# A change to a kernel

A Trainium2 kernel in raw Bass. Each change is traced through the code before it is run; then its result is given, and at the end why.

## The inputs

From the reference program:

~~~python
kernel_name = 'mk_xattn_ffn_d2_seqx_r8_96eee0'
~~~

The reference program's inputs, by name, type and shape:

~~~text
x: float32 [8, 256, 128]
ctx_1024: float32 [8, 256, 128]
itok_BxS_8_8191: int32 [8, 256]
itok_BxS2_1_8191: int32 [8, 256]
mask_BxSxS2_if1: int32 [8, 256, 256]
L0_xattn_wq_w: float32 [128, 128]
L0_xattn_wq_b: float32 [128]
L0_xattn_wk_w: float32 [128, 128]
L0_xattn_wk_b: float32 [128]
L0_xattn_wv_w: float32 [128, 128]
L0_xattn_wv_b: float32 [128]
L0_xattn_wo_w: float32 [128, 128]
L0_xattn_wo_b: float32 [128]
L0_ffn_Wg: float32 [128, 8]
L0_ffn_bg: float32 [8]
L0_ffn_W1: float32 [8, 128, 512]
L0_ffn_b1: float32 [8, 512]
L0_ffn_W2: float32 [8, 512, 128]
L0_ffn_b2: float32 [8, 128]
L1_xattn_W_q: float32 [128, 128]
L1_xattn_W_k: float32 [128, 128]
L1_xattn_W_v: float32 [128, 128]
L1_xattn_W_o: float32 [128, 128]
L1_ffn_W_fc: float32 [512, 128]
L1_ffn_W_proj: float32 [128, 512]
~~~

## The kernel

This version passes the check below. Parts that the changes do not touch are left out, as marked.

~~~python
from contextlib import ExitStack
import numpy as np
import concourse.bass as bass
from concourse import mybir
F32 = mybir.dt.float32
F16 = mybir.dt.float16
BF16 = mybir.dt.bfloat16
I32 = mybir.dt.int32
U32 = mybir.dt.uint32
ALU = mybir.AluOpType
ACT = mybir.ActivationFunctionType
AX = mybir.AxisListType
P = 128
B, S, D, H = 8, 256, 128, 16
DH = D // H
QT = S // P
NT = B * QT
HG = 4
NG = H // HG
NE, HID = 8, 512
# ... lines 21 to 24 left out
W_CHUNK = W_BLOCKS // B
SLOT_TILES = NT + NE - 1
QK = 16.0
SC = QK * QK
MROW = 64.0
WS = 64.0
XT_BUFS, X_BUFS, H_BUFS, HF_BUFS, Y_BUFS = 4, 3, 4, 3, 3
PARTS = 3
KB = 32
KS = KB // 4
NBUF = 3
MASKED = -1e30
def constants():
    eye = np.eye(P, dtype=np.float32)
    before = np.triu(np.ones((P, P), np.float32), 1)
    rows = np.zeros((P, 3), np.float32)
    for r in range(P):
        rows[r, 0] = MROW if r % 4 == 3 and r % KB // 4 < PARTS else 0.0
        rows[r, 1] = MROW if r < KB and PARTS <= r % KS < 2 * PARTS else 0.0
# ... lines 44 to 55 stand in the diff
    names = ["ctx_loaded", "norm_own", "xvar", "xrstd", "xn_ready", "xnT_done", "xnT_copied",
             "q_done", "q_copied", "k_done", "k_copied", "v_done", "v_copied", "q_hi", "q_lo",
             "k_hi", "k_lo", "k_rep", "q_tile", "p1_done", "max_done", "m_parts", "own",
             "mT_done", "mT_copied", "m_rows", "p2_done", "exp_done", "pv_done", "o_copied", "ot_done",
             "ot_norm", "o_rc", "aT_done", "aT_copied", "op_done", "x_added"]
    ly = {n: sem(f"L{index}_{n}") for n in names}
    ly.update(index=index, bias=index == 0, position=index == 1)
    if ly["position"]:
        ly["k_pos"] = sem(f"L{index}_k_pos")
    else:
        ly["x_biased"] = sem(f"L{index}_x_biased")
        ly["vb_turned"], ly["ob_made"] = sem(f"L{index}_vb_turned"), sem(f"L{index}_ob_made")
    return ly
def build(nc, t, out):
    with ExitStack() as ctx:
        def sb(name, shape, dt=F32):
            return ctx.enter_context(nc.sbuf_tensor(name, shape, dt))
        def psum(name, shape, dt=F32):
            return ctx.enter_context(nc.psum_tensor(name, shape, dt))
        def sem(name):
            return ctx.enter_context(nc.semaphore(name))
        X = sb("X", [P, NT + QT, D])
# ... lines 78 to 80 left out
        W = {}
# ... lines 82 to 89 left out
        xn = [sb(f"xn{i}", [P, QT, D]) for i in range(2)]
# ... lines 91 to 103 left out
        q_const = sb("q_const", [KB, NG, S], F16)
# ... lines 105 to 107 left out
        mparts = [sb(f"mparts{i}", [P, 2, QT, HG, KS, 2], F16) for i in range(2)]
        mT = [sb(f"mT{i}", [2 * KB, S], F16) for i in range(2)]
        Pt = [sb(f"Pt{i}", [P, HG, QT * S]) for i in range(NG)]
        Osb = [sb(f"Osb{i}", [P, NG, S]) for i in range(2)]
        rc = sb("rc", [P, QT, H])
        rsum = sb("rsum", [P, QT, H])
        attn = sb("attn", [P, QT, D])
        aT = sb("aT", [P, S])
        S1 = [psum(f"S1_{i}", [P, QT, S]) for i in range(2)]
        S2 = [psum(f"S2_{i}", [P, 2, QT, S]) for i in range(2)]
        M = [psum(f"M{i}", [P, 512]) for i in range(2)]
        M16 = [m[:, :].bitcast(F16) for m in M]
        O_BANK = (1, 0, 1, 1)
        pos_i = sb("pos_i", [P, S], I32)
        pos_f = sb("pos_f", [P, S])
        slope = sb("slope", [P, 1])
        pos_r = sb("pos_r", [P, S])
# ... lines 125 to 141 stand in the diff
        b1c = sb("b1c", [P, HC, NE])
        braw = sb("braw", [P, NE * D // P])
        brest = sb("brest", [P, NE * D // P])
        bparts = sb("bparts", [P, PARTS, NE * D // P], F16)
        b2rows = sb("b2rows", [P, NE * D], F16)
        ones16 = sb("ones16", [P, P], F16)
        wg = sb("wg", [P, NE])
        bg = sb("bg", [P, NE])
# ... lines 150 to 156 stand in the diff
        t1 = sb("t1", [P, NT, NE])
        t2 = sb("t2", [P, NT, NE])
        first = sb("first", [P, NT])
        gate = sb("gate", [P, NT])
# ... lines 161 to 164 left out
        cnt_i = sb("cnt_i", [P, NE], I32)
        cnt_s = sb("cnt_s", [P, NE], I32)
        ntile = sb("ntile", [P, NE])
        tend = sb("tend", [P, NE])
        tstart = sb("tstart", [P, NE])
        slotf = sb("slotf", [P, NT])
        slot = sb("slot", [P, NT], I32)
# ... lines 172 to 179 stand in the diff
        mv_all = sb("mv_all", [P, NT, 2])
        ve_all = sb("ve_all", [P, NT])
        rstd_all = sb("rstd_all", [P, NT])
        xt = [sb(f"xt{i}", [P, D]) for i in range(XT_BUFS)]
        x_t = [sb(f"x_t{i}", [P, P]) for i in range(X_BUFS)]
        w1_t = [sb(f"w1_t{i}", [P, HC, P]) for i in range(X_BUFS)]
        hf = [sb(f"hf{i}", [P, HID]) for i in range(HF_BUFS)]
# ... lines 187 to 195 stand in the diff
        wpr = sb("wpr", [P, HC, D])
        hr, h2 = ([Pt[n][:, 2 * i:2 * i + 2, :].rearrange("p a (k n) -> p (a k) n", k=QT) for i in range(2)]
                  for n in range(2))
        mem = [Pt[2 + i][:, :, :].rearrange("p i (k n) -> p (i k) n", n=S) for i in range(2)]
        spike = [sb(f"spike{i}", [P, STEPS, S], F16) for i in range(2)]
# ... lines 201 to 203 left out
        fin = [sb(f"fin{i}", [P, QT, D]) for i in range(2)]
        ff = {n: sem(f"ff_{n}") for n in ("norm_own", "var", "rstd", "xn", "xT", "xTc", "h", "relu", "sq", "y",
                                          "yc", "mem", "above", "spike", "count", "out", "stored0", "stored1")}
        block = ctx.enter_context(nc.Block())
        def slots_loop(eng, slot_fn):
            for s in range(-3, B + 1):
# ... lines 210 to 212 left out
        def exists(s, d):
            return s is None or 0 <= s + d < B
        def attention_on_tensor(pe, ly, masked, ffn=None):
            def rows_of(h):
                return slice(KB * (h % HG), KB * (h % HG) + KB)
            def p1(b, h, q):
                mm = pe.matmul(S1[h % 2][:, q, :], Qt[b % NBUF][rows_of(h), h // HG, q * P:(q + 1) * P],
                               Kt[b % NBUF][rows_of(h), h // HG, :], start=True, stop=not masked)
                if masked:
                    mm = pe.matmul(S1[h % 2][:, q, :], eye_bf[:, :], mask_bias[:, b * QT + q, :], start=False, stop=True)
                return mm
            def p2(b, pair, hh, k):
                h = 2 * (pair ^ 1) + hh
                mm = pe.matmul(S2[pair % 2][:, hh, k, :], Kt[b % NBUF][rows_of(h), h // HG, k * P:(k + 1) * P],
                               Qt[b % NBUF][rows_of(h), h // HG, :], start=True, stop=not masked)
                for q in range(QT if masked else 0):
                    mm = pe.matmul(S2[pair % 2][:, hh, k, q * P:(q + 1) * P],
# ... lines 230 to 257 left out
            def pv(b, par, g):
# ... lines 259 to 261 left out
                for k in range(QT):
                    for i in range(HG):
                        mm = pe.matmul(M[O_BANK[g]][32 * i:32 * i + 32, 0:S], Vt[par][:, k, HG * g + i, :],
                                       Pt[g][:, i, k * S:(k + 1) * S], start=(k == 0), stop=(k == QT - 1))
                mm.then_inc(ly["pv_done"], 1)
            def m_turn(b, par, half, bank):
                pe.wait_ge(ly["m_parts"], 2 * b + half + 1)
                for q in range(QT):
                    mm = pe.transpose(M16[bank][0:2 * KB, q * P:(q + 1) * P],
                                      mparts[par][:, half, q, :, :, :].rearrange("p i k g -> p (i k g)"), eye16[:, :])
                mm.then_inc(ly["mT_done"], 1)
            def slot_fn(b, par, s):
                new, nxt, cur, old, older = (exists(s, d) for d in (2, 1, 0, -1, -2))
                par1 = 1 - par
                if s == -1 and ly["bias"]:
                    pe.wait_ge(loaded_x, 16 * N_LOADS_X)
                    pe.matmul(M[1][:, 0:D], vb[:, :], W["o", 0][:, :], start=True, stop=True).then_inc(ly["vb_turned"], 1)
# ... lines 279 to 281 left out
                if ffn and s == B:
                    pe.wait_ge(ly["exp_done"], 8 * B - 1)
# ... lines 284 to 290 left out
                if new:
# ... lines 292 to 302 left out
                    for q in range(QT):
                        mm = pe.transpose(M[0][:, q * P:(q + 1) * P], xn[par][:, q, :], eye[:, :])
                    mm.then_inc(ly["xnT_done"], 1)
# ... lines 306 to 328 left out
                if nxt:
# ... lines 330 to 333 left out
                    for k in range(QT):
                        mm = pe.matmul(M[0][:, k * D:(k + 1) * D], ctxT[par1][:, k * P:(k + 1) * P],
                                       W["v", ly["index"]][:, :], start=True, stop=True)
                    mm.then_inc(ly["v_done"], 1)
                if old:
                    pe.wait_ge(ly["o_copied"], 4 * b + 1 if cur else 4 * b)
                    used = eye[:, :].rearrange("p (i r) -> p i r", r=32)[:, :, 0:DH + 1]
                    for q in range(QT):
                        for g in range(NG):
                            n = (q * NG + g) * HG * (DH + 1)
                            mm = pe.matmul(M[1][:, n:n + HG * (DH + 1)], Osb[par1][:, g, q * P:(q + 1) * P], used,
                                           start=True, stop=True)
                    mm.then_inc(ly["ot_done"], 1)
                gate = s == B and ly["bias"]
# ... lines 348 to 362 left out
                if old:
                    pe.wait_ge(ly["ot_norm"], b)
                    for q in range(QT):
                        mm = pe.transpose(M[1][:, q * P:(q + 1) * P], attn[:, q, :], eye[:, :])
                    mm.then_inc(ly["aT_done"], 1)
# ... lines 368 to 370 left out
                if old:
# ... lines 372 to 376 left out
                    for q in range(QT):
                        mm = pe.matmul(M[0][:, q * D:(q + 1) * D], aT[:, q * P:(q + 1) * P], W["o", ly["index"]][:, :],
                                       start=True, stop=True)
                    mm.then_inc(ly["op_done"], 1)
# ... lines 381 to 403 left out
        def attention_on_scalar(act, ly, ffn=None):
            def o_copy(b, par, g):
                act.wait_ge(ly["pv_done"], 4 * b + g + 1)
                act.activation(Osb[par][:, g, :], M[O_BANK[g]][:, 0:S], ACT.Identity,
                               bias=rows[:, 2:3] if ly["position"] else 0.0).then_inc(ly["o_copied"], 1)
            def slot_fn(b, par, s):
                new, nxt, cur, old, older = (exists(s, d) for d in (2, 1, 0, -1, -2))
                def exp(i):
                    if not cur:
                        return
                    if i % 2 == 0 and old:
                        act.wait_ge(ly["pv_done"], 4 * b - 3 + i // 2)
                    act.wait_ge(ly["p2_done"], 8 * b + i + 1)
                    j = 1 - i % 2
                    act.activation(Pt[i // 2][:, 2 * j:2 * j + 2, :].rearrange("p a n -> p (a n)"),
                                   S2[i % 2][:, :, :, :].rearrange("p a k n -> p (a k n)"), ACT.Exp,
                                   scale=1.0 / SC).then_inc(ly["exp_done"], 1)
# ... lines 421 to 438 left out
                if new:
# ... lines 440 to 442 left out
                    act.activation(qf[:, :], M[0][:, 0:S], ACT.Identity, bias=qkbs[:, 0:1] if ly["bias"] else 0.0,
                                   scale=QK / float(np.sqrt(DH))).then_inc(ly["q_copied"], 1)
# ... lines 445 to 464 left out
                gate = s == B and ly["bias"]
# ... lines 466 to 481 left out
        def norm_stats(v, b, own, var, applied=None):
            for q in range(QT):
                i = v.bn_stats(st6[:, q, :], X[:, b * QT + q, :])
            i.then_inc(own, 1)
            v.wait_ge(own, 2 * b + 1)
# ... lines 487 to 491 left out
            i.then_inc(own, 1)
            v.wait_ge(own, 2 * b + 2)
            v.tensor_scalar(ve[:, :], mv[:, :, 1], EPS, None, ALU.add).then_inc(var, 1)
# ... lines 495 to 511 left out
        def attention_on_vector(v, ly, ffn=None):
# ... lines 513 to 525 left out
            def o_norm(b):
# ... lines 527 to 532 left out
                v.tensor_tensor(attn[:, :, :].rearrange("p q (h d) -> p (q h) d", d=DH), ot[:, :, 0:DH],
                                rc[:, :, :].rearrange("p q h -> p (q h)").unsqueeze(2).to_broadcast([P, QT * H, DH]),
                                ALU.mult).then_inc(ly["ot_norm"], 1)
# ... lines 536 to 539 left out
            def slot_fn(b, par, s):
# ... lines 541 to 552 left out
                if s == -2 and ly["position"]:
                    v.wait_ge(moe["gathered1"], 16 * QT)
# ... lines 555 to 557 left out
                if s == -1 and ly["bias"]:
                    v.wait_ge(ly["vb_turned"], 1)
                    v.tensor_tensor(ob[:, :], ob[:, :], M[1][:, 0:D], ALU.add).then_inc(ly["ob_made"], 1)
# ... lines 561 to 563 left out
                if nxt:
# ... lines 565 to 567 left out
                    if old:
                        v.wait_ge(ly["pv_done"], 4 * b)
# ... lines 570 to 573 left out
                if gathering:
                    v.wait_ge(moe["gathered"], 16 * (NT - 2 * QT))
# ... lines 576 to 582 left out
                if s == B and ly["bias"]:
                    v.wait_ge(ly["pv_done"], NG * B - 1)
# ... lines 585 to 592 left out
                if old:
# ... lines 594 to 597 left out
                    v.tensor_tensor(x, M[0][:, 0:S], x, ALU.add).then_inc(ly["x_added"], 1)
            slots_loop(v, slot_fn)
        def key_rests_on_gpsimd(pool, ly, b, nxt):
# ... lines 601 to 603 left out
            pool.tensor_tensor(k_lo[:, :], kf[:, :], k_hi[:, :], ALU.subtract).then_inc(ly["k_lo"], 1)
        def attention_on_gpsimd(pool, ly):
            def parts(b, par, half):
                own = nm[par][:, half, :, :, :].rearrange("p q i g -> p (q i) g")
# ... lines 608 to 613 left out
                pool.tensor_scalar(rest, own, 1.0 / MROW, 0.0, ALU.mult, ALU.add).then_inc(ly["own"], 1)
                pool.wait_ge(ly["own"], base + 1)
                pool.tensor_copy(part[0], rest).then_inc(ly["own"], 1)
                pool.wait_ge(ly["own"], base + 2)
                pool.tensor_tensor(rest, rest, part[0], ALU.subtract).then_inc(ly["own"], 1)
                pool.wait_ge(ly["own"], base + 3)
                pool.tensor_copy(part[1], rest).then_inc(ly["own"], 1)
                pool.wait_ge(ly["own"], base + 4)
                pool.tensor_tensor(part[2], rest, part[1], ALU.subtract).then_inc(ly["m_parts"], 1)
            def slot_fn(b, par, s):
# ... lines 624 to 634 left out
                if new:
# ... lines 636 to 638 left out
                    pool.tensor_tensor(q_lo[par][:, :], qf[:, :], q_hi[par][:, :], ALU.subtract).then_inc(ly["q_lo"], 1)
# ... lines 640 to 644 left out
                        norm_root(pool, b + 3, ly["xvar"], ly["xrstd"])
                        norm_apply_on_gpsimd(pool, ly, b + 3, nxt, 1 - par)
                if nxt and ly["bias"]:
                    pool.wait_ge(ly["ob_made"], 1)
                    pool.tensor_tensor(X[:, (b + 1) * QT:(b + 2) * QT, :], X[:, (b + 1) * QT:(b + 2) * QT, :],
# ... lines 650 to 655 stand in the diff
              .then_inc(moe["weights"], 16)
        def context_on_sync(sp, ly, b, par):
            sp.dma_start(ctxT[par][:, :], t["ctxT"][:, b + 2, :]).then_inc(ly["ctx_loaded"], 16)
        def keys_on_sync(sp, ly, b, nxt):
            sp.wait_ge(ly["k_lo"], b + 3)
# ... lines 661 to 664 left out
            tile = Kt[(b + 2) % NBUF]
# ... lines 666 to 674 left out
        def attention_on_sync(sp, ly, late):
            def rows_of_maximum(b, half):
# ... lines 677 to 679 left out
                sp.dma_start(Qt[b % NBUF][3:P:4, 2 * half:2 * half + 2, :], mT[half][:, :]).then_inc(ly["m_rows"], 16)
            def slot_fn(b, par, s):
# ... lines 682 to 701 left out
                if s in (-1, 0, 1):
                    for dst, src in late[s + 1::3]:
                        sp.dma_start(dst, src).then_inc(loaded_late, 16)
# ... lines 705 to 709 left out
        GATE_AHEAD = B - 2
        def gate_stats(v, start, end):
            v.wait_ge(ly[0]["x_added"], end // QT)
# ... lines 713 to 715 left out
        def gate_variances(v, start, end):
# ... lines 717 to 722 left out
            v.tensor_scalar(ve_all[:, start:end], mv_all[:, start:end, 1], EPS, None, ALU.add).then_inc(moe["var"], 1)
        def gate_norms(v, start, end):
            v.wait_ge(moe["rstd"], 2 if start else 1)
            for b in range(start, end):
# ... lines 727 to 729 left out
                ii.then_inc(moe["xn"], 1)
        def gate_on_vector(v):
# ... lines 732 to 734 left out
            v.wait_ge(loaded_late, 16 * N_LATE)
            v.wait_ge(moe["gm"], B)
            v.tensor_tensor(logit[:, :, :], S1[0][:, 0, 0:NT * NE].rearrange("p (t e) -> p t e", e=NE),
                            bg[:, :].unsqueeze(1).to_broadcast([P, NT, NE]), ALU.add).then_inc(moe["logit"], 1)
# ... lines 739 to 744 left out
        def gate_products(pe, start, end):
            if start == 0:
                pe.wait_ge(loaded_late, 16 * N_LATE)
                pe.wait_ge(ly[0]["max_done"], H * B)
            for b in range(start, end):
                if b < B:
                    pe.wait_ge(moe["xn"], b + 1)
                    if b >= 2:
                        pe.wait_ge(moe["xTc"], b - 1)
                    for q in range(QT):
                        mm = pe.transpose(gate_bank(b)[:, q, :], xn2[:, b * QT + q, :], eye[:, :])
                    mm.then_inc(moe["xT"], 1)
                if b >= 1:
                    c = b - 1
                    pe.wait_ge(moe["xTc"], b)
                    for q in range(QT):
                        i = c * QT + q
                        mm = pe.matmul(S1[0][:, 0, i * NE:(i + 1) * NE], gT[c % 2][:, q * P:(q + 1) * P], wg[:, :],
                                       start=True, stop=True)
                    mm.then_inc(moe["gm"], 1)
        def gate_on_tensor(pe):
            gate_products(pe, GATE_AHEAD, B + 1)
            pe.wait_ge(moe["onehot"], 1)
# ... lines 768 to 773 stand in the diff
                if b >= 2:
                    act.wait_ge(moe["gm"], b - 1)
                act.activation(gT[b % 2][:, :].rearrange("p (q n) -> p q n", q=QT), gate_bank(b), ACT.Copy) \
                   .then_inc(moe["xTc"], 1)
        def gate_on_scalar(act):
            gate_copies(act, GATE_AHEAD, B)
            act.wait_ge(moe["r"], 5)
            act.activation(t2[:, :, :].rearrange("p t e -> p (t e)"), t1[:, :, :].rearrange("p t e -> p (t e)"),
                           ACT.Exp).then_inc(moe["exp"], 1)
        def route_on_vector(v):
            count = [0]
            def step(ins):
                ins.then_inc(moe["r"], 1)
                count[0] += 1
                v.wait_ge(moe["r"], count[0])
            v.wait_ge(moe["logit"], 1)
            te = [P, NT, NE]
            num = route_c[:, 0, :].rearrange("p (t e) -> p t e", e=NE)
            step(v.tensor_reduce(top[:, :], logit[:, :, :], AX.X, ALU.max))
            step(v.tensor_tensor(t1[:, :, :], logit[:, :, :], top[:, :].unsqueeze(2).to_broadcast(te), ALU.is_equal))
            step(v.tensor_tensor(t2[:, :, :], t1[:, :, :], num, ALU.mult))
            step(v.tensor_reduce(first[:, :], t2[:, :, :], AX.X, ALU.min))
            v.tensor_tensor(onehot[:, :, :], num, first[:, :].unsqueeze(2).to_broadcast(te), ALU.is_equal).then_inc(moe["onehot"], 1)
            step(v.tensor_tensor(t1[:, :, :], logit[:, :, :], top[:, :].unsqueeze(2).to_broadcast(te), ALU.subtract))
            v.wait_ge(moe["ranks"], 2)
            step(v.tensor_copy(tot[:, :, :], M[1][:, 0:P].rearrange("p (t e) -> p e t", e=NE)))
            step(v.tensor_tensor_scan(cum[:, :, :].rearrange("p e t -> p (e t)"), route_c[:, 1, :],
                                      tot[:, :, :].rearrange("p e t -> p (e t)"), 0.0, ALU.mult, ALU.add))
            step(v.tensor_scalar(cnt_i[:, :], cum[:, :, NT - 1], float(P - 1), None, ALU.add))
            step(v.tensor_scalar(cnt_s[:, :], cnt_i[:, :], 7, None, ALU.arith_shift_right))
            step(v.tensor_copy(ntile[:, :], cnt_s[:, :]))
            step(v.tensor_tensor_scan(tend[:, :], ones32[:, 0:NE], ntile[:, :], 0.0, ALU.mult, ALU.add))
            step(v.tensor_tensor(tstart[:, :], tend[:, :], ntile[:, :], ALU.subtract))
            step(v.tensor_tensor(rbase[:, :, :], cum[:, :, :], tot[:, :, :], ALU.subtract))
            step(v.scalar_tensor_tensor(rbase[:, :, :], tstart[:, :].unsqueeze(2).to_broadcast([P, NE, NT]), float(P),
                                        rbase[:, :, :], ALU.mult, ALU.add))
            step(v.tensor_tensor(cum[:, :, :], M[0][:, 0:P].rearrange("p (t e) -> p e t", e=NE), rbase[:, :, :], ALU.add))
# ... lines 811 to 816 stand in the diff
            step(v.tensor_reduce(expf[:, :], cmp[:, :, :], AX.X, ALU.add))
            v.tensor_scalar(expert[:, :], expf[:, :], float(NE - 1), None, ALU.min).then_inc(moe["slots"], 1)
# ... lines 819 to 880 stand in the diff
        def is_tile(j):
            return 0 <= j < SLOT_TILES
        def tiles_loop(slot_fn):
            for s in range(-3, SLOT_TILES + 2):
# ... lines 885 to 910 stand in the diff
            pe.wait_ge(moe["slots"], 2)
            pe.wait_ge(moe["weights"], 16 * B)
            pe.wait_ge(moe["brows"], 16 * PARTS)
            first_keys_on_tensor(pe, ly[1])
            def second_weights(e, c):
                w = w_ff[:, NE * HC:, :].rearrange("p (e c) n -> p e (c n)", e=NE)
                return w[:, bass.ds(e, 1), c * P:(c + 1) * P].rearrange("p e n -> p (e n)")
            def experts_of(j, n):
                _, values = nc.values_load_multi_w_load_instructions(
                    expert[0:1, j:j + n], engines=[mybir.EngineType.PE], min_val=0, max_val=NE - 1,
                    skip_runtime_bounds_check_because="a tile's expert is a count of experts, clamped to the last")
                return values
            def first(j):
                pe.wait_ge(moe["w1"], j + 1)
                pe.wait_ge(moe["xc"], j + 1)
                if j >= H_BUFS:
                    pe.wait_ge(moe["hf"], j - H_BUFS + 1)
                for c in range(HC):
                    mm = pe.matmul(S2[j % H_BUFS // 2][:, j % 2, c // 2, (c % 2) * P:(c % 2 + 1) * P],
                                   w1_t[j % X_BUFS][:, c, :], x_t[j % X_BUFS][:, :], start=True, stop=True)
                mm.then_inc(moe["h"], 1)
            def turn(j):
                pe.wait_ge(moe["xt"][j % XT_BUFS], 16 * (j // XT_BUFS + 1))
                if j == 0:
                    pe.wait_ge(ly[1]["k_copied"], 1)
                if j >= 2:
                    pe.wait_ge(moe["xc"], j - 1)
                pe.transpose(M[j % 2][:, 0:P], xt[j % XT_BUFS][:, :], eye[:, :]).then_inc(moe["tT"], 1)
            def second(j, e):
                pe.wait_ge(moe["hf"], j + 1)
                if j >= 2:
                    pe.wait_ge(moe["ysb"], j - 1)
# ... lines 943 to 945 left out
                pe.matmul(o, ones16[:, :], b2rows[:, bass.ds(e * D, D)], start=False, stop=True).then_inc(moe["y"], 1)
# ... lines 947 to 958 left out
        def experts_on_scalar(act):
            keys_on_scalar(act, ly[1], -2, False)
            act.wait_ge(moe["slots"], 2)
            for j in range(SLOT_TILES):
# ... lines 963 to 966 left out
                for c in range(HC):
                    i = act.activation(hf[j % HF_BUFS][:, c * P:(c + 1) * P],
                                       S2[j % H_BUFS // 2][:, j % 2, c // 2, (c % 2) * P:(c % 2 + 1) * P],
                                       ACT.Silu, bias=b1c[:, c, bass.ds(e, 1)])
                i.then_inc(moe["hf"], 1)
        def experts_on_vector(v):
            def w1_of(e):
                w = w_ff[:, 0:NE * HC, :].rearrange("p (e c) n -> p e (c n)", e=NE)
                return w[:, bass.ds(e, 1), :].rearrange("p e n -> p (e n)")
            v.wait_ge(moe["slots"], 2)
            v.wait_ge(moe["weights"], 16 * B)
            def slot_fn(s):
                if is_tile(s + 3):
# ... lines 980 to 983 left out
                    v.tensor_copy(w1_t[j % X_BUFS][:, :, :].rearrange("p c n -> p (c n)"),
                                  w1_of(e)).then_inc(moe["w1"], 1)
                    v.wait_ge(moe["tT"], j + 1)
                    v.tensor_copy(x_t[j % X_BUFS][:, :], M[j % 2][:, 0:P]).then_inc(moe["xc"], 1)
                if is_tile(s - 1):
                    j = s - 1
                    v.wait_ge(moe["y"], j + 1)
# ... lines 991 to 997 stand in the diff
        def add_experts(v, start, end):
            for i in range(start, end):
                ii = v.scalar_tensor_tensor(X[:, i, :], yg[:, i, :], gate[:, i:i + 1], X[:, i, :], ALU.mult, ALU.add)
            ii.then_inc(moe["x"], 1)
# ... lines 1002 to 1012 left out
        def ffn_on_vector(v):
            def apply(b, par):
                if reused(b):
                    v.wait_ge(ff["xT"], b - 1)
                norm_apply(v, b, xn[par], ff["rstd"], ff["xn"])
# ... lines 1018 to 1034 left out
            def result(b, par):
                v.wait_ge(ff["count"], b + 1)
                if reused(b):
                    v.wait_ge(ff[f"stored{par}"], 8 * (b - par))
                v.scalar_tensor_tensor(fin[par][:, :, :].rearrange("p q d -> p (q d)"), S1[1][:, 0, :], 1.0 / STEPS,
                                       X[:, bass.ds(QT * b, QT), :].rearrange("p q d -> p (q d)"),
                                       ALU.mult, ALU.add).then_inc(ff["out"], 1)
# ... lines 1042 to 1054 left out
        def ffn_on_tensor(pe):
            def slot_fn(b, par, s):
                if s == -1:
                    pe.wait_ge(ly[1]["x_added"], B)
                if exists(s, 2):
# ... lines 1060 to 1062 left out
                    for c in range(HC):
                        mm = pe.matmul(S2[par][:, c // 2, c % 2, :], wfc[:, c * P:(c + 1) * P], gT[par][:, :],
                                       start=True, stop=True)
                    mm.then_inc(ff["h"], 1)
                if exists(s, 3):
                    pe.wait_ge(ff["xn"], b + 4)
                    if s != -3:
                        pe.wait_ge(ff["xTc"], b + 3)
                    for q in range(QT):
                        mm = pe.transpose(S1[0][:, q, 0:P], xn[1 - par][:, q, :], eye[:, :])
                    mm.then_inc(ff["xT"], 1)
                if exists(s, 1):
# ... lines 1075 to 1077 left out
                    for q in range(QT):
                        for c in range(HC):
                            mm = pe.matmul(M[1 - par][:, q * D:(q + 1) * D], h2[1 - par][:, c, q * P:(q + 1) * P], wpr[:, c, :],
                                           start=(c == 0), stop=(c == HC - 1))
                    mm.then_inc(ff["y"], 1)
                if exists(s, -1):
# ... lines 1084 to 1086 left out
                    for k in range(STEPS):
                        mm = pe.matmul(S1[1][:, 0, :], eye16[:, :], spike[1 - par][:, k, :], start=(k == 0),
                                       stop=(k == STEPS - 1))
                    mm.then_inc(ff["count"], 1)
            return slot_fn
        def ffn_on_scalar(act):
            def slot_fn(b, par, s):
# ... lines 1094 to 1119 left out
                if exists(s, -1):
                    act.wait_ge(ff["above"], b)
                    if reused(b - 1):
                        act.wait_ge(ff["count"], b - 2)
                    act.activation(spike[1 - par][:, :, :], above[:, :, :], ACT.Sign).then_inc(ff["spike"], 1)
            return slot_fn
        def ffn_on_sync(sp):
            for b in range(B):
# ... lines 1128 to 1130 left out
            for par in range(2):
                sp.wait_ge(ff[f"stored{par}"], 16 * (B // 2))
        @block.sync
        def _(sp):
            first = QT * 2
            context_on_sync(sp, ly[0], -2, 0)
            for dst, src in [(W["k", 0][:, :], t["wk0"]), (X[:, 0:first, :], t["x"][:, 0:first, :]), (W["q", 0][:, :], t["wq0"])]:
                sp.dma_start(dst, src).then_inc(loaded, 16)
            for dst, src in [(X[:, first:NT, :], t["x"][:, first:NT, :]), (W["v", 0][:, :], t["wv0"]),
                             (W["o", 0][:, :], t["wo0"])]:
                sp.dma_start(dst, src).then_inc(loaded_x, 16)
            late = [(W[n, 1][:, :], t[f"w{n}1"]) for n in "qkvo"]
            late += [(slope[:, :], t["c_slope"]), (before[:, :], t["c_before"]), (route_c[:, :, :], t["c_route"]),
                     (wg[:, :], t["wg"]), (bg[:, :], t["bg"].partition_broadcast(P)), (braw[:, :], t["braw"]), (b1c[:, :, :], t["b1c"]),
                     (wfc[:, :], t["wfc"]), (wpr[:, :, :], t["wpr"])]
            late += [(pos_i[b * H:(b + 1) * H, :], t["pos"][b:b + 1, :].partition_broadcast(H)) for b in range(B)]
# ... lines 1147 to 1161 stand in the diff
        @block.gpsimd
        def _(pool):
            pool.wait_ge(loaded, 16 * N_LOADS)
# ... lines 1165 to 1171 stand in the diff
        @block.scalar
        def _(act):
            for dst, src in [(qkb[:, :], t["qkb"]), (eye[:, :], t["c_eye"]), (rows[:, :], t["c_rows"])]:
                act.dma_start(dst, src).then_inc(loaded, 16)
# ... lines 1176 to 1178 left out
            act.wait_ge(inited, N_INIT)
# ... lines 1180 to 1184 left out
            attention_on_scalar(act, ly[1], ffn)
            ffn_loop(act, ffn)
        @block.vector
        def _(v):
# ... lines 1189 to 1195 stand in the diff
                v.memset(Kt[i][:, :, :], 0.0).then_inc(zeroed, 1)
            v.memset(q_const[:, :, :], 0.0).then_inc(zeroed, 1)
            for i in range(2):
                v.memset(mparts[i][:, :, :, :, :, :], 0.0).then_inc(zeroed, 1)
                v.memset(Vt[i][:, :, :, :], 0.0).then_inc(zeroed, 1)
            v.memset(pos_parts[:, :, :], 0.0).then_inc(zeroed, 1)
            v.wait_ge(zeroed, N_ZEROED)
            for i in range(2):
                v.memset(mparts[i][:, :, :, :, PARTS:2 * PARTS, :].rearrange("p a q i k g -> p (a q i) (k g)"), MROW).then_inc(inited, 1)
                v.memset(Vt[i][:, :, :, DH], 1.0).then_inc(inited, 1)
            v.memset(pos_parts[:, 0:PARTS, :], MROW).then_inc(inited, 1)
            v.wait_ge(loaded, 16 * N_LOADS)
# ... lines 1208 to 1214 stand in the diff
            v.tensor_scalar(qkbs[:, 0:1], qkb[:, 0:1], QK / float(np.sqrt(DH)), None, ALU.mult).then_inc(inited, 1)
            v.tensor_scalar(qkbs[:, 1:2], qkb[:, 1:2], QK, None, ALU.mult).then_inc(inited, 1)
            v.wait_ge(inited, N_INIT)
# ... lines 1218 to 1225 stand in the diff
            ffn_loop(v, ffn)
        @block.tensor
        def _(pe):
            pe.wait_ge(loaded, 16 * N_LOADS)
            pe.wait_ge(inited, N_INIT)
# ... lines 1231 to 1238 stand in the diff
            with pe.If(any_masked == 1):
                attention_on_tensor(pe, ly[1], True, ffn)
            with pe.Else():
                attention_on_tensor(pe, ly[1], False, ffn)
            ffn_loop(pe, ffn)
def head_order():
    return [(HG * g + i) * DH + d for i in range(HG) for d in range(DH) for g in range(NG)]
def kernel(**inputs):
    import concourse.bacc as bacc
    from concourse.bass_utils import run_bass_kernel_spmd
    a = {k: np.asarray(v) for k, v in inputs.items()}
    lay = np.ascontiguousarray
    qo = ko = head_order()
    arrays = {
        "x": lay(a["x"].reshape(NT, P, D).transpose(1, 0, 2)),
        "ctxT": lay(a["ctx_1024"].transpose(2, 0, 1)),
        "pos": lay(a["itok_BxS2_1_8191"]),
        "qkb": lay(np.stack([a["L0_xattn_wq_b"][qo], a["L0_xattn_wk_b"][ko], a["L0_xattn_wv_b"]], axis=1)),
        "ob": a["L0_xattn_wo_b"],
        "mask": lay(a["mask_BxSxS2_if1"].reshape(NT, P, S).transpose(1, 0, 2).reshape(P, NT * S)),
# ... lines 1259 to 1279 left out
~~~

## The check

Each version is built for the chip and then run in the instruction-level simulator with its race detector on. The run must end, and the outputs must be finite and agree with the reference within bounds. A version can fail by a data race, a semaphore race, a deadlock, NaN or inf, wrong values, a read of memory that it has not written, or a refusal by the build. The simulator fills memory that was never written with NaN and refuses most reads of bytes that still belong to an earlier tile. The race detector takes semaphore waits and drains, with what follows from them, as order. Queue order serves between TensorE's matmuls and transposes, except in the row-tile case below; on another engine it does not order a compute instruction's write after an earlier compute instruction's read, whatever the distance. It also counts as data races, when nothing orders them, two engines on one PSUM bank and 32-partition quadrant, reads included; two matmuls from different row tiles of one tiling mode into one bank and quadrant; and two Pool instructions in which different Q7 cores both read or both write the same 16 partitions, the cores being counted from each operand's start partition. A wait on an engine's compute instruction covers its earlier compute instructions. Most reads of SBUF or PSUM bytes last written under another tensor's name are refused, padding included.

## Change 1, to the kernel above

~~~diff
--- before.py
+++ after.py
@@ -44,12 +44,13 @@
         rows[r, 2] = 1.0 if r % KB == DH else 0.0
     slopes = (2.0 ** (-8.0 / H)) ** np.arange(1, H + 1, dtype=np.float64)
     slope_col = np.tile(slopes.astype(np.float32), B)[:, None]
-    route = np.zeros((P, 3, P), np.float32)
+    route = np.zeros((P, 4, P), np.float32)
     route[:, 0] = np.tile(np.arange(NE) - NE, NT)
     run = np.ones((NE, NT), np.float32)
     run[:, 0] = 0.0
     route[:, 1] = run.reshape(-1)
     route[:, 2] = np.arange(P)
+    route[:, 3, 0:NT] = np.arange(NT) * P + np.arange(P)[:, None]
     return {"c_eye": eye, "c_before": before, "c_rows": rows, "c_slope": slope_col,
             "c_route": route}
 def layer(index, sem):
@@ -125,17 +126,18 @@
         pos_parts = sb("pos_parts", [P, KS, S], F16)
         mask_bias = sb("mask_bias", [P, NT, S], BF16)
         eye_bf = sb("eye_bf", [P, P], BF16)
-        mask_min = sb("mask_min", [P, 1])
+        mask_min = sb("mask_min", [P, NT])
+        mask_least = sb("mask_least", [P, 1])
         mask_hit = sb("mask_hit", [P, 1])
         mask_any = sb("mask_any", [P, 1], I32)
-        mk = {n: sem(f"mask_{n}") for n in ("raw", "own", "count", "any")}
+        mk = {n: sem(f"mask_{n}") for n in ("raw", "bias", "own", "count", "any")}
         layers = ly = [layer(0, sem), layer(1, sem)]
         loaded, loaded_x, loaded_late, pos_stored = sem("loaded"), sem("loaded_x"), sem("loaded_late"), sem("pos_stored")
         inited, zeroed = sem("inited"), sem("zeroed")
         N_LOADS, N_LOADS_X, N_LATE = 6, 4, 21
         N_PARTS_MADE = 8
         N_ZEROED = NBUF + 1 + 2 + 2 + 1
-        N_INIT = 6 + NBUF + 1 + 2 + 2 + 1 + 5
+        N_INIT = 5 + NBUF + 1 + 2 + 2 + 1 + 5
         pos_dram = nc.dram_tensor("pos_parts_dram", (B, H, KS, S), F16).ap()
         parts_made = sem("parts_made")
         w_ff = sb("w_ff", [P, W_BLOCKS, P])
@@ -150,7 +152,7 @@
         xn2 = Pt[2][:, :, :].rearrange("p i (t d) -> p (i t) d", d=D)
         before = sb("before", [P, P])
         ones32 = sb("ones32", [P, P])
-        route_c = sb("route_c", [P, 3, P])
+        route_c = sb("route_c", [P, 4, P])
         logit = sb("logit", [P, NT, NE])
         top = sb("top", [P, NT])
         onehot = sb("onehot", [P, NT, NE])
@@ -172,8 +174,14 @@
         cmp = sb("cmp", [P, SLOT_TILES, NE])
         expf = sb("expf", [P, SLOT_TILES])
         expert = sb("expert", [P, SLOT_TILES], I32)
-        zero = sb("zero", [P, D])
-        xs_dram = nc.dram_tensor("sorted_x", (SLOT_TILES * P, D), F32).ap()
+        within = sb("within", [P, NT])
+        tile_of = sb("tile_of", [P, NT])
+        tile_i = sb("tile_i", [P, NT], I32)
+        is_tile_of = sb("is_tile_of", [P, NT, SLOT_TILES])
+        token_at = sb("token_at", [P, NT, SLOT_TILES], F16)
+        is_row = sb("is_row", [P, NT, P], F16)
+        source = sb("source", [P, SLOT_TILES], I32)
+        xn_dram = nc.dram_tensor("normed_x", (NT * P, D), F32).ap()
         ys_dram = nc.dram_tensor("sorted_y", (SLOT_TILES * P, D), F32).ap()
         gT = [sb(f"gT{i}", [P, S]) for i in range(2)]
         st_all = sb("st_all", [P, NT, 6])
@@ -187,9 +195,9 @@
         ysb = [sb(f"ysb{i}", [P, D]) for i in range(Y_BUFS)]
         yg = Pt[3][:, :, :].rearrange("p i (t d) -> p (i t) d", d=D)
         moe = {n: sem(f"moe_{n}") for n in (
-            "weights", "bsplit", "brows", "zfill",
+            "weights", "bsplit", "brows", "xn_stored", "rows_known", "tokens_known", "sourced", "source",
             "norm_own", "var", "rstd", "xn", "xT", "xTc", "gm", "logit",
-            "r", "exp", "gate", "onehot", "ranks", "slots", "scattered", "tT", "xc", "w1", "h", "hf", "y", "ysb", "gathered0", "gathered1", "gathered", "x")}
+            "r", "exp", "gate", "onehot", "ranks", "slots", "tT", "xc", "w1", "h", "hf", "y", "ysb", "gathered0", "gathered1", "gathered", "x")}
         moe["xt"] = [sem(f"moe_xt{i}") for i in range(XT_BUFS)]
         moe["stored"] = [sem(f"moe_stored{i}") for i in range(Y_BUFS)]
         wfc = sb("wfc", [P, HID])
@@ -650,6 +658,10 @@
                                        ob[:, :].unsqueeze(1).to_broadcast([P, QT, D]), ALU.add).then_inc(ly["x_biased"], 1)
                 if nxt and ly["position"]:
                     parts(b + 1, 1 - par, 0)
+                if s == 3 and ly["bias"]:
+                    biases_on_gpsimd(pool)
+                if s == 4 and ly["bias"]:
+                    positions_on_gpsimd(pool)
             slots_loop(pool, slot_fn)
         def load_weights(sp, n):
             sp.dma_start(w_ff[:, W_CHUNK * n:W_CHUNK * n + W_CHUNK, :], t["w"][:, W_CHUNK * n:W_CHUNK * n + W_CHUNK, :]) \
@@ -768,6 +780,12 @@
             oh = onehot[:, :, :].rearrange("p t e -> p (t e)")
             pe.matmul(M[0][:, 0:P], before[:, :], oh, start=True, stop=True).then_inc(moe["ranks"], 1)
             pe.matmul(M[1][:, 0:P], ones32[:, :], oh, start=True, stop=True).then_inc(moe["ranks"], 1)
+            pe.wait_ge(moe["tokens_known"], 1)
+            for i in range(NT):
+                if i % 4 == 0:
+                    pe.wait_ge(moe["rows_known"], i // 4 + 1)
+                mm = pe.matmul(S1[1][:, 0, 0:SLOT_TILES], is_row[:, i, :], token_at[:, i, :], start=(i == 0), stop=(i == NT - 1))
+            mm.then_inc(moe["sourced"], 1)
         def gate_copies(act, start, end):
             for b in range(start, end):
                 act.wait_ge(moe["xT"], b + 1)
@@ -811,6 +829,21 @@
             step(v.tensor_tensor(cum[:, :, :], cum[:, :, :], onehot[:, :, :].rearrange("p t e -> p e t"), ALU.mult))
             step(v.tensor_reduce(slotf[:, :], cum[:, :, :].rearrange("p e t -> p t e"), AX.X, ALU.add))
             v.tensor_copy(slot[:, :], slotf[:, :]).then_inc(moe["slots"], 1)
+            v.wait_ge(moe["slots"], 1)
+            step(v.tensor_scalar(tile_i[:, :], slot[:, :], 7, None, ALU.arith_shift_right))
+            step(v.tensor_copy(tile_of[:, :], tile_i[:, :]))
+            step(v.scalar_tensor_tensor(within[:, :], tile_of[:, :], -float(P), slotf[:, :], ALU.mult, ALU.add))
+            ij = [P, NT, SLOT_TILES]
+            step(v.tensor_tensor(is_tile_of[:, :, :], tile_of[:, :].unsqueeze(2).to_broadcast(ij),
+                                 route_c[:, 2, 0:SLOT_TILES].unsqueeze(1).to_broadcast(ij), ALU.is_equal))
+            v.tensor_tensor(token_at[:, :, :], is_tile_of[:, :, :], route_c[:, 3, 0:NT].unsqueeze(2).to_broadcast(ij),
+                            ALU.mult).then_inc(moe["tokens_known"], 1)
+            for i in range(NT):
+                made = v.tensor_scalar(is_row[:, i, :], route_c[:, 2, :], within[:, i:i + 1], None, ALU.is_equal)
+                if i % 4 == 3:
+                    made.then_inc(moe["rows_known"], 1)
+            v.wait_ge(moe["sourced"], 1)
+            v.tensor_copy(source[:, :], S1[1][:, 0, 0:SLOT_TILES]).then_inc(moe["source"], 1)
             je = [P, SLOT_TILES, NE]
             step(v.tensor_tensor(cmp[:, :, :], tend[:, :].unsqueeze(1).to_broadcast(je),
                                  route_c[:, 2, 0:SLOT_TILES].unsqueeze(2).to_broadcast(je), ALU.is_le))
@@ -819,62 +852,78 @@
             v.wait_ge(moe["exp"], 1)
             step(v.tensor_reduce(gsum[:, :], t2[:, :, :], AX.X, ALU.add))
             v.reciprocal(gate[:, :], gsum[:, :]).then_inc(moe["gate"], 1)
-        def biases_on_vector(v):
-            v.memset(b2rows[:, :], 0.0).then_inc(moe["bsplit"], 1)
-            v.tensor_scalar(brest[:, :], braw[:, :], WS, None, ALU.mult).then_inc(moe["bsplit"], 1)
-            v.wait_ge(moe["bsplit"], 2)
-            v.tensor_copy(bparts[:, 0, :], brest[:, :]).then_inc(parts_made, 1)
-            v.wait_ge(parts_made, 1)
-            v.tensor_tensor(brest[:, :], brest[:, :], bparts[:, 0, :], ALU.subtract).then_inc(parts_made, 1)
-            v.wait_ge(parts_made, 2)
-            v.tensor_copy(bparts[:, 1, :], brest[:, :]).then_inc(moe["bsplit"], 1)
-            v.wait_ge(moe["bsplit"], 3)
-            v.tensor_tensor(bparts[:, 2, :], brest[:, :], bparts[:, 1, :], ALU.subtract).then_inc(moe["bsplit"], 1)
-            v.tensor_copy(pos_f[:, :], pos_i[:, :]).then_inc(parts_made, 1)
-            v.wait_ge(parts_made, 3)
-            v.tensor_scalar(pos_r[:, :], pos_f[:, :], slope[:, 0:1], SC / MROW, ALU.mult, ALU.mult).then_inc(parts_made, 1)
-            v.wait_ge(parts_made, 4)
-            v.tensor_copy(pos_parts[:, PARTS, :], pos_r[:, :]).then_inc(parts_made, 1)
-            v.wait_ge(parts_made, 5)
-            v.tensor_tensor(pos_r[:, :], pos_r[:, :], pos_parts[:, PARTS, :], ALU.subtract).then_inc(parts_made, 1)
-            v.wait_ge(parts_made, 6)
-            v.tensor_copy(pos_parts[:, PARTS + 1, :], pos_r[:, :]).then_inc(parts_made, 1)
-            v.wait_ge(parts_made, 7)
-            v.tensor_tensor(pos_parts[:, PARTS + 2, :], pos_r[:, :], pos_parts[:, PARTS + 1, :], ALU.subtract).then_inc(parts_made, 1)
+        def biases_on_gpsimd(pool):
+            pool.wait_ge(loaded_late, 16 * N_LATE)
+            pool.memset(b2rows[:, :], 0.0).then_inc(moe["bsplit"], 1)
+            pool.tensor_scalar(brest[:, :], braw[:, :], WS, 0.0, ALU.mult, ALU.add).then_inc(moe["bsplit"], 1)
+            pool.wait_ge(moe["bsplit"], 2)
+            pool.tensor_copy(bparts[:, 0, :], brest[:, :]).then_inc(parts_made, 1)
+            pool.wait_ge(parts_made, 1)
+            pool.tensor_tensor(brest[:, :], brest[:, :], bparts[:, 0, :], ALU.subtract).then_inc(parts_made, 1)
+            pool.wait_ge(parts_made, 2)
+            pool.tensor_copy(bparts[:, 1, :], brest[:, :]).then_inc(moe["bsplit"], 1)
+            pool.wait_ge(moe["bsplit"], 3)
+            pool.tensor_tensor(bparts[:, 2, :], brest[:, :], bparts[:, 1, :], ALU.subtract).then_inc(moe["bsplit"], 1)
+        def positions_on_gpsimd(pool):
+            pool.tensor_copy(pos_f[:, :], pos_i[:, :]).then_inc(parts_made, 1)
+            pool.wait_ge(parts_made, 3)
+            pool.tensor_scalar(pos_r[:, :], pos_f[:, :], slope[:, 0:1], SC / MROW, ALU.mult, ALU.mult).then_inc(parts_made, 1)
+            pool.wait_ge(parts_made, 4)
+            pool.tensor_copy(pos_parts[:, PARTS, :], pos_r[:, :]).then_inc(parts_made, 1)
+            pool.wait_ge(parts_made, 5)
+            pool.tensor_tensor(pos_r[:, :], pos_r[:, :], pos_parts[:, PARTS, :], ALU.subtract).then_inc(parts_made, 1)
+            pool.wait_ge(parts_made, 6)
+            pool.tensor_copy(pos_parts[:, PARTS + 1, :], pos_r[:, :]).then_inc(parts_made, 1)
+            pool.wait_ge(parts_made, 7)
+            pool.tensor_tensor(pos_parts[:, PARTS + 2, :], pos_r[:, :], pos_parts[:, PARTS + 1, :], ALU.subtract).then_inc(parts_made, 1)
         def mask_raw(n):
             return Pt[n][:, :, :].rearrange("p i n -> p (i n)").bitcast(I32)
-        def mask_on_sync(sp):
-            sp.wait_ge(ly[0]["pv_done"], NG * B)
-            for n in range(2):
-                sp.dma_start(mask_raw(n), t["mask"][:, n * 2048:(n + 1) * 2048]).then_inc(mk["raw"], 16)
-        def mask_on_vector(v):
-            v.wait_ge(mk["raw"], 32)
-            for n in range(2):
-                v.tensor_scalar(mask_bias[:, n * NT // 2:(n + 1) * NT // 2, :].rearrange("p t n -> p (t n)"),
-                                mask_raw(n), 0.0, MASKED, ALU.is_equal, ALU.mult).then_inc(mk["own"], 1)
-            v.wait_ge(mk["own"], 2)
-            v.tensor_reduce(mask_min[:, :], mask_bias[:, :, :].rearrange("p t n -> p (t n)"), AX.X, ALU.min).then_inc(mk["own"], 1)
-            v.wait_ge(mk["own"], 3)
-            v.tensor_scalar(mask_hit[:, :], mask_min[:, :], 0.0, None, ALU.is_lt).then_inc(mk["own"], 1)
+        MASK_LOADS = 8
+        def mask_on_sync(sp, n):
+            w = NT * S // MASK_LOADS
+            if n:
+                sp.wait_ge(mk["raw"], 16 * n)
+            sp.dma_start(mask_raw(n // 4)[:, n % 4 * w:n % 4 * w + w], t["mask"][:, n * w:n * w + w]).then_inc(mk["raw"], 16)
+        def mask_on_vector(v, i):
+            if i:
+                v.wait_ge(mk["bias"], i)
+                v.tensor_reduce(mask_min[:, i - 1:i], mask_bias[:, i - 1, :], AX.X, ALU.min).then_inc(mk["own"], 1)
+            if i % 2 == 0:
+                v.wait_ge(mk["raw"], 16 * (i // 2 + 1))
+            v.tensor_scalar(mask_bias[:, i, :], mask_raw(i // 8)[:, i % 8 * S:i % 8 * S + S], 0.0, MASKED,
+                            ALU.is_equal, ALU.mult).then_inc(mk["bias"], 1)
+        def mask_count_on_vector(v):
+            v.wait_ge(mk["bias"], NT)
+            v.tensor_reduce(mask_min[:, NT - 1:NT], mask_bias[:, NT - 1, :], AX.X, ALU.min).then_inc(mk["own"], 1)
+            v.wait_ge(mk["own"], NT)
+            v.tensor_reduce(mask_least[:, :], mask_min[:, :], AX.X, ALU.min).then_inc(mk["own"], 1)
+            v.wait_ge(mk["own"], NT + 1)
+            v.tensor_scalar(mask_hit[:, :], mask_least[:, :], 0.0, None, ALU.is_lt).then_inc(mk["own"], 1)
             v.wait_ge(mk["count"], 1)
             v.tensor_scalar(mask_any[:, :], S2[0][:, 0, 0, 0:1], 1.0, None, ALU.min).then_inc(mk["any"], 1)
         def mask_on_tensor(pe):
-            pe.wait_ge(mk["own"], 4)
+            pe.wait_ge(mk["own"], NT + 2)
+            pe.wait_ge(moe["hf"], SLOT_TILES)
             pe.matmul(S2[0][:, 0, 0, 0:1], ones32[:, :], mask_hit[:, :], start=True, stop=True).then_inc(mk["count"], 1)
-        def scatter_on_gpsimd(pool):
-            pool.wait_ge(moe["slots"], 1)
-            pool.wait_ge(moe["xn"], B)
-            pool.wait_ge(moe["zfill"], 16)
-            for i in range(NT):
-                pool.indirect_dma_start(xs_dram, bass.IndirectOffsetOnAxis(ap=slot[:, i:i + 1].bitcast(U32), axis=0),
-                                        xn2[:, i, :], None).then_inc(moe["scattered"], 16)
+        def inputs_on_gpsimd(pool, start, end):
+            for j in range(start, end):
+                if j >= XT_BUFS:
+                    pool.wait_ge(moe["tT"], j - XT_BUFS + 1)
+                pool.indirect_dma_start(xt[j % XT_BUFS][:, :], None, xn_dram,
+                                        bass.IndirectOffsetOnAxis(ap=source[:, j:j + 1].bitcast(U32), axis=0)) \
+                    .then_inc(moe["xt"][j % XT_BUFS], 16)
         def gather(pool, start, end):
             for i in range(start, end):
                 pool.indirect_dma_start(yg[:, i, :], None, ys_dram,
                                         bass.IndirectOffsetOnAxis(ap=slot[:, i:i + 1].bitcast(U32), axis=0)) \
                     .then_inc(moe[f"gathered{i // QT}" if i < 2 * QT else "gathered"], 16)
         def gather_on_gpsimd(pool):
+            pool.wait_ge(moe["source"], 1)
+            pool.wait_ge(moe["xn_stored"], 16 * 2)
+            inputs_on_gpsimd(pool, 0, XT_BUFS)
             key_rests_on_gpsimd(pool, ly[1], -2, False)
+            inputs_on_gpsimd(pool, XT_BUFS, SLOT_TILES)
+            pool.wait_ge(moe["slots"], 1)
             for i in range(Y_BUFS):
                 pool.wait_ge(moe["stored"][i], 16 * len(range(i, SLOT_TILES, Y_BUFS)))
             gather(pool, 0, 2 * QT)
@@ -885,26 +934,21 @@
                 slot_fn(s)
         def reused(b):
             return not isinstance(b, int) or b >= 2
+        def normed_on_sync(sp, start, end):
+            sp.wait_ge(moe["xn"], end)
+            rows_out = xn_dram.rearrange("(i p) d -> p i d", p=P)
+            sp.dma_start(rows_out[:, start * QT:end * QT, :], xn2[:, start * QT:end * QT, :]).then_inc(moe["xn_stored"], 16)
         def experts_on_sync(sp):
             context_on_sync(sp, ly[1], -2, 0)
-            sp.wait_ge(moe["scattered"], 16 * NT)
-            sp.wait_ge(moe["slots"], 2)
-            def load(j):
-                if j >= XT_BUFS:
-                    sp.wait_ge(moe["tT"], j - XT_BUFS + 1)
-                sp.dma_start(xt[j % XT_BUFS][:, :], xs_dram.rearrange("(j p) d -> j p d", p=P)[j, :, :]) \
-                  .then_inc(moe["xt"][j % XT_BUFS], 16)
             def store(j):
                 sp.wait_ge(moe["ysb"], j + 1)
                 sp.dma_start(ys_dram.rearrange("(j p) d -> j p d", p=P)[j, :, :], ysb[j % Y_BUFS][:, :]) \
                   .then_inc(moe["stored"][j % Y_BUFS], 16)
             def slot_fn(s):
-                if s + 2 >= 0 and is_tile(s + 2 + XT_BUFS):
-                    load(s + 2 + XT_BUFS)
                 if is_tile(s - 1):
                     store(s - 1)
-            for j in range(XT_BUFS):
-                load(j)
+                if 0 <= s < MASK_LOADS:
+                    mask_on_sync(sp, s)
             keys_on_sync(sp, ly[1], -2, False)
             tiles_loop(slot_fn)
         def experts_on_tensor(pe):
@@ -991,7 +1035,10 @@
                     if j >= Y_BUFS:
                         v.wait_ge(moe["stored"][j % Y_BUFS], 16 * (j // Y_BUFS))
                     v.tensor_copy(ysb[j % Y_BUFS][:, :], S1[j % 2][:, 0, 0:D]).then_inc(moe["ysb"], 1)
+                if 0 <= s - 3 < NT:
+                    mask_on_vector(v, s - 3)
             tiles_loop(slot_fn)
+            mask_count_on_vector(v)
             v.wait_ge(moe["gate"], 1)
             v.wait_ge(moe["gathered0"], 16 * QT)
             add_experts(v, 0, QT)
@@ -1147,15 +1194,13 @@
             assert len(late) == N_LATE
             keys_on_sync(sp, ly[0], -2, False)
             attention_on_sync(sp, ly[0], late)
-            sp.wait_ge(inited, N_INIT)
-            sp.dma_start(xs_dram.rearrange("(j p) d -> p j d", p=P), zero[:, :].unsqueeze(1).to_broadcast([P, SLOT_TILES, D])) \
-              .then_inc(moe["zfill"], 16)
-            mask_on_sync(sp)
+            normed_on_sync(sp, 0, GATE_AHEAD)
             sp.wait_ge(moe["bsplit"], 4)
             for c in range(PARTS):
                 sp.dma_start(b2rows[c:c + 1, :], bparts[:, c, :]).then_inc(moe["brows"], 16)
             sp.wait_ge(parts_made, N_PARTS_MADE)
             sp.dma_start(pos_dram.rearrange("b h k n -> (b h) k n"), pos_parts[:, :, :]).then_inc(pos_stored, 16)
+            normed_on_sync(sp, GATE_AHEAD, B)
             experts_on_sync(sp)
             attention_on_sync(sp, ly[1], [])
             ffn_on_sync(sp)
@@ -1165,7 +1210,6 @@
             pool.wait_ge(inited, N_INIT)
             attention_on_gpsimd(pool, ly[0])
             gate_on_gpsimd(pool)
-            scatter_on_gpsimd(pool)
             gather_on_gpsimd(pool)
             attention_on_gpsimd(pool, ly[1])
             ffn_on_gpsimd(pool)
@@ -1189,7 +1233,6 @@
             v.memset(X[:, NT:NT + QT, :], 0.0).then_inc(inited, 1)
             v.memset(mhalf[:, :], -0.5).then_inc(inited, 1)
             v.memset(minus_one[:, :], -1.0).then_inc(inited, 1)
-            v.memset(zero[:, :], 0.0).then_inc(inited, 1)
             v.memset(ones32[:, :], 1.0).then_inc(inited, 1)
             v.memset(ones16[:, :], 1.0 / WS).then_inc(inited, 1)
             for i in range(NBUF):
@@ -1208,7 +1251,7 @@
             for i in range(NBUF):
                 v.tensor_scalar(Kt[i][:, :, :], Kt[i][:, :, :], rows[:, 0:1], None, ALU.add).then_inc(inited, 1)
             v.tensor_scalar(q_const[:, :, :], q_const[:, :, :], rows[0:KB, 1:2], None, ALU.add).then_inc(inited, 1)
-            v.wait_ge(inited, 6)
+            v.wait_ge(inited, 5)
             v.tensor_scalar(vb[:, :], ones32[:, :], qkb[:, 2:3], None, ALU.mult).then_inc(inited, 1)
             v.tensor_copy(eye16[:, :], eye[:, :]).then_inc(inited, 1)
             v.tensor_copy(eye_bf[:, :], eye[:, :]).then_inc(inited, 1)
@@ -1218,8 +1261,6 @@
             attention_on_vector(v, ly[0])
             gate_on_vector(v)
             route_on_vector(v)
-            biases_on_vector(v)
-            mask_on_vector(v)
             experts_on_vector(v)
             ffn = ffn_on_vector(v)
             attention_on_vector(v, ly[1], ffn)
@@ -1231,8 +1272,8 @@
             first_keys_on_tensor(pe, ly[0])
             attention_on_tensor(pe, ly[0], False)
             gate_on_tensor(pe)
+            experts_on_tensor(pe)
             mask_on_tensor(pe)
-            experts_on_tensor(pe)
             pe.wait_ge(mk["any"], 1)
             any_masked = pe.value_load(mask_any[0:1, 0:1], min_val=0, max_val=1)
             ffn = ffn_on_tensor(pe)
~~~

### Trace

**Step 1. Hunks in order.**
- `constants`: `route` grows to 4 planes; plane 3 holds `i*P + p` in columns 0..15.
- Declarations: `mask_min` becomes [P, NT]; `mask_least` and the semaphore `mask_bias` are new; `N_INIT` drops by one.
- `route_c` becomes [P, 4, P].
- `zero` and `xs_dram` go. `within`, `tile_of`, `tile_i`, `is_tile_of`, `token_at`, `is_row`, `source` and `xn_dram` come.
- `moe`: `zfill` and `scattered` go; `xn_stored`, `rows_known`, `tokens_known`, `sourced` and `source` come.
- Pool runs the bias split at s=3 and the position split at s=4 of layer 0.
- TensorE: 16 matmuls into `S1[1][:, 0, 0:23]`. VectorE builds their operands and copies out `source`.
- Mask: eight loads and sixteen pieces spread over the tile loop; the count matmul moves after the experts.
- Scatter plus plain load is replaced by an indirect gather from `xn_dram` into `xt`.
- Sync stores `xn2` in two parts; its old waits and the zero fill go.

**Step 2. Init counts.** The memsets ahead of the Kt ones that increment `inited` are X, mhalf, minus_one, zero, ones32 and ones16, six before. Without `zero` there are five. `v.wait_ge(inited, 5)` and `N_INIT = 5 + ...` follow, and the memset of `ones32` is among the five before `vb` reads it. No printed line uses `zero` any more.

**Step 3. Is the index arithmetic right?** Take slot 300: `tile_i` = 300 >> 7 = 2 and `within` = 2·(−128)+300 = 44. `is_row[p,i,r]` is 1 at r=44, and `token_at[p,i,j]` is i·128+p at j=2. The matmul gives out[r,j] = Σ is_row[p,i,r]·token_at[p,i,j], so out[44,2] is the token number. Slots are distinct, so one term is nonzero per occupied cell.

Are token numbers exact in F16? The largest is 15·128+127 = 2047, below 2048, so every integer is exact; the products add in fp32 PSUM. An empty slot gives 0, which names row 0 of `xn_dram`, a written row; its result is never gathered. `xn_dram.rearrange("(i p) d -> p i d")` puts tile i, partition p at row i·128+p, matching plane 3.

**Step 4. VectorE hazards in routing.** `slot` is read after `v.wait_ge(moe["slots"], 1)`. `tile_i`, `tile_of`, `within` and `is_tile_of` are each made inside `step`, which waits on its own increment. `is_row[:, i, :]` goes to 16 separate places. `made.then_inc` at i=3,7,11,15 gives 1..4, and TensorE waits for `i // 4 + 1` at i=0,4,8,12; a wait on an instruction covers its earlier ones. ScalarE's `moe["r"], 5` still counts top, t1, t2, first and the subtract, all before the new steps.

**Step 5. Bank S1[1].** Shape [P, 2, 256] fp32 is 2048 bytes, one bank. Could ScalarE still be reading it as a gate bank? The definition of `gate_bank` is left out, but TensorE's last trip b=8 waits `moe["xTc"], 8`, after all copies. Layer 0's maxima are past by `max_done`, H·B. VectorE's logit read is of S1[0], another bank.

The copy to `source` waits `sourced`, set by the last matmul. The next writer is `second(1)`, which waits `hf` 2. That follows `first(1)`, which waits `xc` 2, a VectorE increment issued after the source copy. Ordered.

The group's first matmul has start at i=0, and nothing else opens a group in that bank between; the Trainium skill's PSUM page says that the first one clears the bits of the whole bank, which suits a lone group.

**Step 6. xn_dram, who writes and who waits.** Sync waits `moe["xn"], 6`, stores tiles 0..11, later waits 8 and stores 12..15. Pool waits `xn_stored` ≥ 32, the sum of both. The Trainium skill's DMA page warns about two DMAs in flight on one semaphore; only the full total is awaited here, so an early partial cannot pass. `xn2` lies in Pt[2]; its next writer is layer 1's exp, far behind this wait through xt, tT and the experts.

**Step 7. xt ring.** j=0..3 go without a wait, each with its own `xt` semaphore. j=4 waits `tT` 1, the transpose of tile 0. j=22 waits `tT` 19, transpose 18, the same buffer 2. `turn(22)` waits xt[2] ≥ 16·6 = 96; tiles 2,6,10,14,18,22 are six. The offsets `source` are written under `moe["source"]`, which Pool waits first. The call shape equals that of the kept `gather`.

**Step 8. Pool biases and positions.** `loaded_late` 336 covers braw, slope and pos_i. Late loads go out from sync at s=-1,0,1, while Pool reaches this at s=3; the inner waits of sync's slots are left out, but work two slots earlier cannot need Pool's s=3. Counts: bsplit 1,2 (memset, scale), parts_made 1, 2, bsplit 3, 4; then parts_made 3 to 8, equal to `N_PARTS_MADE`. Every in-place subtract follows a wait on the copy that read its input. All operands start at partition 0, so each Q7 core keeps its own partitions. All are in SBUF, with no PSUM operand. `pos_parts` was initialised by VectorE under `inited`, which Pool awaited.

**Step 9. Mask loads: is Pt[0] free without the removed `pv_done` wait?** Sync now waits `moe["xn"], 8` before its tile loop. The last norms read X after `x_added`, which follows `op_done`, issued behind the last PV matmul on TensorE. So the order still exists. Load n covers 512 columns of Pt[n//4]; piece i reads Pt[i//8], columns (i%8)·256, which is load i//2. i=0 waits 16, i=2 waits 32, i=14 waits 128. `sp.wait_ge(mk["raw"], 16 * n)` keeps one load in flight.

Can the loop stall? VectorE's piece 0 comes at slot 3, needing sync's slot 0, which has no store. Piece 14 at slot 17 needs sync's slot 7, whose store(6) needs `ysb` 7; VectorE has passed 16. Slots run to 24, and piece 15 is at 18.

**Step 10. Mask count.** `own`: 15 in the loop, 16, 17 for least, 18 for hit; TensorE waits 18. Each min waits `bias` i. S2[0] was read by ScalarE's Silu; `moe["hf"], 23` closes that. VectorE reads S2[0] after `count`, and layer 1 starts after `mk["any"]`. This also orders layer 1's exp writes to Pt[0..1] behind VectorE's mask reads.

**Step 11. Cycles at the start of the experts.** Pool issues four gathers, then `key_rests`, which needs ScalarE's keys, which need TensorE's first keys. Those wait `slots` 2, weights, brows and the sync context load. Sync's brows need only Pool's layer 0. `turn(0)` needs xt[0] and `k_copied`. Sync's keys need `k_lo`. Nobody waits backwards. Sync dropped its `slots` wait, but the stores wait `ysb`. The final gather waits all `stored` counts.

**Step 12. Yg.** `gather` writes Pt[3]; Pool is behind `xn_stored`, hence behind layer 0's PV reads. SBUF grows by roughly 6.5 KiB; the total cannot be formed from the printed lines.

**Step 13. Weighing.** No fault stands. The riskiest new access is the mask load into Pt[0] without its old wait, closed by `sp.wait_ge(moe["xn"], end)` with end = 8. Residual doubt lies in unprinted lines and space. The forecast is a pass.

Verdict before the run: it passes the check (chance of passing: 83 in 100).

### Result

The version passed the check. It also gave the right result on a Trainium2 chip.

## Why change 1 passed

A near version failed with a semaphore race:

~~~text
SemaphoreRace: DVE (I-3698) waits for semaphore $100 mask_raw >= 16, which can be met by SP (I-267) (incremented it to 16) and also by SP (I-273) (incremented it to 48): on hardware the wait may pass after either.
~~~

From that version to this one:

~~~diff
--- before.py
+++ after.py
@@ -882,12 +882,15 @@
         def mask_on_sync(sp, n):
             w = NT * S // MASK_LOADS
+            if n:
+                sp.wait_ge(mk["raw"], 16 * n)
             sp.dma_start(mask_raw(n // 4)[:, n % 4 * w:n % 4 * w + w], t["mask"][:, n * w:n * w + w]).then_inc(mk["raw"], 16)
         def mask_on_vector(v, i):
+            if i:
+                v.wait_ge(mk["bias"], i)
+                v.tensor_reduce(mask_min[:, i - 1:i], mask_bias[:, i - 1, :], AX.X, ALU.min).then_inc(mk["own"], 1)
             if i % 2 == 0:
                 v.wait_ge(mk["raw"], 16 * (i // 2 + 1))
             v.tensor_scalar(mask_bias[:, i, :], mask_raw(i // 8)[:, i % 8 * S:i % 8 * S + S], 0.0, MASKED,
                             ALU.is_equal, ALU.mult).then_inc(mk["bias"], 1)
-            if i:
-                v.tensor_reduce(mask_min[:, i - 1:i], mask_bias[:, i - 1, :], AX.X, ALU.min).then_inc(mk["own"], 1)
         def mask_count_on_vector(v):
             v.wait_ge(mk["bias"], NT)
~~~

The easiest place to break is `mk["raw"]`, one semaphore shared by eight DMA loads. VectorE uses partial counts: piece 0 waits 16, piece 2 waits 32, and so on up to 128 for piece 14.

The near version issued load n without waiting for load n−1. Its message says that `mask_raw >= 16` can be met by SP I-267, which brought the count to 16, and by I-273, which brought it to 48; likely these are the first and third loads. The message points to the rule: an increment that a wait does not count must be ordered after the wait or after the increments that it counts. The Trainium skill's DMA page gives the chip's reason: a DMA's engines finish independently, so a later load's increments can fill an earlier load's count while its data is still missing.

`sp.wait_ge(mk["raw"], 16 * n)` keeps load n from being issued until loads 0 to n−1 have counted in full. So 16·(n+1) can be reached only when load n has landed, and VectorE's `v.wait_ge(mk["raw"], 16 * (i // 2 + 1))` names exactly one load.

The same hunk also puts `v.wait_ge(mk["bias"], i)` before the minimum of piece i−1, where the near version read that piece with no wait on that count. The message does not mention this; that lack alone was not run.

The trace in hindsight. Two statements say too much. Step 11 has sync's brows need only Pool's layer 0; they also stand behind `normed_on_sync(sp, 0, GATE_AHEAD)`, which waits for `moe["xn"]` 6 from `gate_norms`, and since that comes before the experts no cycle follows. Step 10's "layer 1 starts after `mk["any"]`" holds for the attention on TensorE; layer 1's first keys run earlier, inside `experts_on_tensor`. Step 9 decides: it quotes `sp.wait_ge(mk["raw"], 16 * n)` and notes one load in flight. It does not pose the race on partial counts that this line prevents; step 6 raises that warning, but only for `xn_stored`, where the full 32 is awaited. Step 13 ranks Pt[0] as the riskiest access instead.

Recounted and right: `own` 18, `raw` 128, xt[2] 96, and growth of 6,652 bytes per partition.

Steps 5, 8, 9 and 11 lean in part on left-out lines: `gate_bank`, sync's inner waits, the wait before `x_added`, and the first keys' waits. The pass settles these doubts, and the space doubt, for the check; the separate chip run gave the right result.

To carry over. When one load is split into several DMAs that share a semaphore and a consumer waits for partial counts, check that each DMA beyond an awaited count is issued only after that count has been reached in full, or that each in-flight load has its own semaphore.
